# A change to a kernel

A Trainium2 kernel in raw Bass. Each change is traced through the code before it is run; then its result is given, and at the end why.

## The inputs

From the reference program:

~~~python
kernel_name = 'mk_gnn_preln_d4_gnn_r8_35d8ca'
~~~

The reference program's inputs, by name, type and shape:

~~~text
x: float32 [12500, 64]
src: int32 [212500]
dst: int32 [212500]
edge_attr_32: float32 [212500, 32]
L0_gnn_Wh: float32 [4, 64, 64]
L0_gnn_weight: float32 [256, 64]
L1_gnn_W: float32 [64, 128]
L1_gnn_b: float32 [64]
L2_gnn_W1: float32 [64, 128]
L2_gnn_as1: float32 [8, 16]
L2_gnn_ad1: float32 [8, 16]
L2_gnn_b1: float32 [128]
L2_gnn_W2: float32 [128, 128]
L2_gnn_as2: float32 [8, 16]
L2_gnn_ad2: float32 [8, 16]
L2_gnn_b2: float32 [128]
L2_gnn_W3: float32 [128, 64]
L2_gnn_as3: float32 [1, 64]
L2_gnn_ad3: float32 [1, 64]
L2_gnn_b3: float32 [64]
L2_gnn_Wp: float32 [64, 64]
L2_gnn_bp: float32 [64]
L3_gnn_u: float32 [64]
L3_gnn_W1a: float32 [96, 128]
L3_gnn_b1a: float32 [128]
L3_gnn_W1b: float32 [128, 128]
L3_gnn_b1b: float32 [128]
L3_gnn_W1c: float32 [128, 64]
L3_gnn_b1c: float32 [64]
L3_gnn_W2a: float32 [129, 128]
L3_gnn_b2a: float32 [128]
L3_gnn_W2b: float32 [128, 64]
L3_gnn_b2b: float32 [64]
~~~

## The kernel

This version passes the check below. Parts that the changes do not touch are left out, as marked.

~~~python
from contextlib import ExitStack
import numpy as np
import concourse.bass as bass
from concourse import mybir
F32 = mybir.dt.float32
BF16 = mybir.dt.bfloat16
I32 = mybir.dt.int32
ALU = mybir.AluOpType
ACT = mybir.ActivationFunctionType
AX = mybir.AxisListType
P = 128
N = 12500
E = 212500
D = 64
# ... lines 15 to 17 left out
GT = 16
# ... lines 19 to 30 left out
QT = 4
QUADS = GT // QT
BANK = 512
CHUNK = NT // 7
SPAN = 7
SPANS = NT // SPAN
VALUES = SPAN * HEADS
ROUND = 1.5 * 2 ** 23
NEUTRAL = EP + T
CHUNKS = [slice(t, t + CHUNK) for t in range(0, NT, CHUNK)]
G4 = range(4)
B2 = range(2)
# ... lines 43 to 46 left out
class Tally:
    def __init__(self, ph, name, per_turn=0, inc=1, ahead=0):
        self.sem, self.per_turn, self.inc, self.ahead = ph.sem(name), per_turn, inc, ahead
    def at(self, it, n):
        return it * (self.per_turn * self.inc) + (n * self.inc + self.ahead)
# ... lines 52 to 65 left out
    def ps(self, name, shape, dt=F32):
        return self.stack.enter_context(self.nc.psum_tensor(f"{self.name}_{name}", shape, dt))
# ... lines 68 to 94 left out
def scatter(e, table, index, rows, bound=None):
# ... lines 96 to 121 left out
def spans_of(ts):
    return slice(ts.start // SPAN, ts.stop // SPAN)
# ... lines 124 to 136 left out
class Kernel:
# ... lines 138 to 172 left out
        ph = Phase(self.nc, "const")
# ... lines 174 to 193 left out
        ph.run(gpsimd=gpsimd, vector=vector)
# ... lines 195 to 201 left out
        both = ph.ps("d_ps", [P, BANK])
        ps, off_ps = both[:, 0:P], both[:, P:P + 1]
# ... lines 204 to 258 left out
    def first_pass(self, table, out, last):
        ph = Phase(self.nc, "e0")
        U = len(G4) * QUADS
        source, out_v = by_group(self.pairs_d), by_group(out)
        ends_v = last.rearrange("a (g t) c -> g a t c", t=GT)
        rows = self.edge_rows
        key = [ph.sb(f"key{k}", [P, GT]) for k in G4]
        got = [ph.sb(f"got{k}", [P, GT, D]) for k in G4]
        equal = [ph.sb(f"equal{k}", [P, GT, P]) for k in B2]
# ... lines 268 to 288 left out
        pick = [[ph.sb(f"pick{end}_{odd}", [P, P]) for odd in B2] for end in B2]
# ... lines 290 to 345 left out
        def at(q):
            return q // QUADS, slice((q % QUADS) * QT, (q % QUADS + 1) * QT)
# ... lines 348 to 418 left out
        def gpsimd(e):
            for end in B2:
                for odd in B2:
                    e.memset(pick[end][odd][:, :], 0.0).then_inc(pick_zero, 1)
            e.wait_ge(pick_zero, 4)
            for end in B2:
                for odd in B2:
                    e.affine_select(out=pick[end][odd][:, :], in_=pick[end][odd][:, :], compare_op=ALU.not_equal, fill=1.0,
                                    base=2 * HI * end - odd, pattern=[[1, P]], channel_multiplier=-2).then_inc(picked, 1)
# ... lines 428 to 461 left out
        def dve_equal(e, it, q):
# ... lines 463 to 468 left out
            e.tensor_tensor(equal[k % 2][:, tiles, :], ps_key[q % 2][:, :, :], over(key[buf(k)][:, tiles], P),
# ... lines 470 to 558 left out
        def act_copy(e, it, q):
# ... lines 560 to 562 left out
            e.activation(outs[k % 2][:, tiles, :], ps_sum[q % 2][:, :, 0:D], ACT.Copy).then_inc(copied.sem, 1)
# ... lines 564 to 569 left out
        def act_halve(e, it, q):
# ... lines 571 to 573 left out
            e.activation(equal_b[k % 2][:, tiles, :], equal[k % 2][:, tiles, :], ACT.Copy).then_inc(halved.sem, 1)
# ... lines 575 to 610 left out
        def pe_nodes(e, it, q):
            if in_last_turn(it) and q == U - 1:
                e.wait_ge(picked, 4)
                e.wait_ge(halves_in, 1)
                for end in B2:
                    for odd in B2:
                        last_i = e.matmul(ps_nodes[:, end, :], pick[end][odd][:, :], halves[:, end * LO + odd * P:end * LO + (odd + 1) * P],
                                          start=odd == 0, stop=odd == 1)
# ... lines 619 to 623 left out
        def pe_sums(e, it, q):
# ... lines 625 to 628 left out
            for i in range(QT):
                t = tiles.start + i
                last_i = e.matmul(ps_sum[q % 2][:, i, 0:D], equal[k % 2][:, t, :], got[buf(k)][:, t, :], start=True, stop=True)
# ... lines 632 to 638 left out
        ph.run(sync=sync, gpsimd=gpsimd, vector=vector, scalar=scalar, tensor=tensor)
    def sort(self):
        ph = Phase(self.nc, "sort0")
# ... lines 642 to 661 left out
        U = 2 * GT
# ... lines 663 to 677 left out
        moved = [Tally(ph, f"moved{k}", 1, GT * 32, ahead=16) for k in B2]
# ... lines 679 to 682 left out
        def sync(e):
            count_sync(e)
            with e.Fori(0, IT) as it:
                for k in B2:
                    e.wait_ge(filled.sem, filled.at(it, k - 1))
                    e.wait_ge(moved[k].sem, moved[k].at(it, 0))
# ... lines 689 to 692 left out
        def vector(e):
# ... lines 694 to 698 left out
            def values(it, s):
                k, t = divmod(s, GT)
# ... lines 701 to 706 left out
            def place(it, k):
                e.wait_ge(look_read.sem, look_read.at(it, (k + 1) * GT))
                e.wait_ge(moved[k].sem, moved[k].at(it, 0))
# ... lines 710 to 718 left out
            with e.Fori(0, IT) as it:
                for k in B2:
# ... lines 721 to 727 left out
                    e.wait_ge(moved[k].sem, moved[k].at(it, 0))
# ... lines 729 to 740 left out
                                                   num[k][:, a, 0, t:t + 1], None, ALU.is_equal)
                        last.then_inc(hotted.sem, 1)
                        if s % GT:
                            values(it, s - 1)
                    values(it, k * GT + GT - 1)
                    place(it, k)
            e.sem_inc(look_read.sem, GT)
        def tensor(e):
            count_tensor(e)
            e.wait_ge(known, 1)
            e.sem_inc(looked.sem, looked.ahead)
            e.sem_inc(updated.sem, updated.ahead)
            e.matmul(ps_table[:, 0:P], self.ident[:, :], self.start_pos[:, 0, :], start=True, stop=True).then_inc(first, 1)
            def spread(it, s):
                k, t = divmod(s, GT)
                if t == 0:
                    e.wait_ge(split.sem, split.at(it, k + 1))
                e.wait_ge(bc_read.sem, bc_read.at(it, s - 1))
                e.wait_ge(bc_seen.sem, bc_seen.at(it, s - 1))
                e.transpose(ps_hi[s % 2][:, 0:P], num[k][:, 0, 0, t:t + 1].to_broadcast([P, P]), self.ident[:, :])
                e.transpose(ps_bc[s % 2][:, 0:P], num[k][:, 2, 0, t:t + 1].to_broadcast([P, P]), self.ident[:, :]).then_inc(bcast.sem, 1)
            with e.Fori(0, IT) as it:
                for s in range(U):
                    if s % GT == 0:
                        spread(it, s)
                    if (s + 1) % GT:
                        spread(it, s + 1)
                    e.wait_ge(tabled.sem, tabled.at(it, s))
                    e.wait_ge(hotted.sem, hotted.at(it, s + 1))
                    e.matmul(ps_table[:, 0:P], hot[s % 2][:, 0, :], hot[s % 2][:, 1, :], start=False, stop=True,
                             skip_group_check=True).then_inc(updated.sem, 1)
                    e.wait_ge(hotted_t.sem, hotted_t.at(it, s + 1))
                    e.wait_ge(look_read.sem, look_read.at(it, s - 1))
                    e.matmul(ps_look[s % 2][:, 0:P], hot_t[s % 2][:, :], table[s % 2][:, :], start=True, stop=True).then_inc(looked.sem, 1)
        def scalar(e):
            e.sem_inc(bc_seen.sem, bc_seen.ahead)
            e.sem_inc(hotted_t.sem, hotted_t.ahead)
            e.wait_ge(first, 1)
            e.activation(table[0][:, :], ps_table[:, 0:P], ACT.Copy).then_inc(table0, 1)
            e.wait_ge(table0, 1)
            e.sem_inc(tabled.sem, tabled.ahead)
            e.wait_ge(ready, 1)
            def distance(it, s):
                e.wait_ge(bcast.sem, bcast.at(it, s + 1))
                e.wait_ge(hotted_t.sem, hotted_t.at(it, s - 1))
                e.activation(dist[s % 2][:, :], ps_hi[s % 2][:, 0:P], ACT.Abs, scale=-1.0, bias=self.iota_part[:, :]).then_inc(bc_seen.sem, 1)
            def one_hot_t(it, s):
                e.wait_ge(bc_seen.sem, bc_seen.at(it, s + 1))
                e.wait_ge(looked.sem, looked.at(it, s - 1))
                e.activation(hot_t[s % 2][:, :], dist[s % 2][:, :], ACT.Relu, scale=-1.0, bias=one[:, :]).then_inc(hotted_t.sem, 1)
            with e.Fori(0, IT) as it:
                for s in range(U):
                    if s % GT == 0:
                        distance(it, s)
                        one_hot_t(it, s)
                    if (s + 1) % GT:
                        distance(it, s + 1)
                    e.wait_ge(updated.sem, updated.at(it, s + 1))
                    e.activation(table[(s + 1) % 2][:, :], ps_table[:, 0:P], ACT.Copy).then_inc(tabled.sem, 1)
                    if (s + 1) % GT:
                        one_hot_t(it, s + 1)
        def gpsimd(e):
            e.wait_ge(self.attr_copied, 16)
            for k in B2:
                e.dma_start(ph.prime(), self.ident[0:16, 0:1]).then_inc(moved[k].sem, 16)
            with e.Fori(0, IT) as it:
                for k in B2:
                    e.wait_ge(filled.sem, filled.at(it, k + 1))
                    e.wait_ge(placed.sem, placed.at(it, k + 1))
                    e.sem_inc(turns, 1)
                    for t in range(GT):
                        if t and t % QT == 0:
                            e.wait_ge(look_read.sem, look_read.at(it, (k + 1) * GT + t - 2 * QT))
                            e.sem_inc(turns, 1)
                        scatter(e, self.pairs_d, dest[k][:, t:t + 1], pair[k][:, t, :]).then_inc(moved[k].sem, 16)
                        scatter(e, self.attr_d, dest[k][:, t:t + 1], attr[k][:, t, :]).then_inc(moved[k].sem, 16)
            for k in B2:
                e.wait_ge(moved[k].sem, moved[k].at(0, IT))
        ph.run(sync=sync, vector=vector, tensor=tensor, scalar=scalar, gpsimd=gpsimd, when=self.unsorted)
    def sort_rows(self):
# ... lines 821 to 827 stand in the diff
        num = [ph.sb(f"num{k}", [P, 3, GT]) for k in G4]
        equal = [ph.sb(f"equal{k}", [P, GT, P], BF16) for k in G4]
        value = [ph.sb(f"value{k}", [P, GT, 3 * D], BF16) for k in G4]
        rows = [ph.sb(f"rows{k}", [P, GT, 1 + D]) for k in G4]
        hot_hi = [self.feat[:, k * QT:(k + 1) * QT, 0:D].bitcast(BF16) for k in G4]
        hot_lo = [ph.sb(f"hot_lo{k}", [P, QT, P], BF16) for k in G4]
        hot_t = [ph.sb(f"hot_t{k}", [P, QT, P]) for k in G4]
        table = [ph.sb(f"table{k}", [P, P]) for k in G4]
        before = ph.sb("before", [P, QT, P])
        junk = [self.feat[:, k * QT:(k + 1) * QT, 0:D].bitcast(BF16) for k in range(2 * n4, 3 * n4)]
        junk_l = [ph.sb(f"junk_l{k}", [P, P]) for k in G4]
        rank, base = ([ph.sb(f"{name}{k}", [P, GT]) for k in G4] for name in ("rank", "base"))
        pos, dest = ([ph.sb(f"{name}{k}", [P, GT], I32) for k in G4] for name in ("pos", "dest"))
        tmp = [ph.sb(f"tmp{k}", [P, 2, GT], I32) for k in B2]
        one = ph.sb("one", [P, 1])
        dist, dist_h = ([self.feat[:, k * QT:(k + 1) * QT, 0:D].bitcast(BF16) for k in (first, first + 1)] for first in (n4, n4 + 2))
# ... lines 844 to 850 stand in the diff
        split = Tally(ph, "split", n4, ahead=n4)
        bcast = Tally(ph, "bcast", U)
        bc_read = Tally(ph, "bc_read", U, ahead=2)
        bc_seen = Tally(ph, "bc_seen", U, ahead=2)
        hotted_t = Tally(ph, "hotted_t", U, ahead=2)
        dist_made = Tally(ph, "dist_made", U * QT)
        hotted_hi = Tally(ph, "hotted_hi", U)
        hotted_lo = Tally(ph, "hotted_lo", U)
        looked = Tally(ph, "looked", U, ahead=4)
# ... lines 860 to 867 stand in the diff
        first, table0, ready, turns, tail_moved = (ph.sem(k) for k in ("first", "table0", "ready", "turns", "tail_moved"))
        spread = SpreadStarts(self, ph, 1, self.own_rows, self.values1, "own")
        TG = P // GT
        BLOCKS = NG // TG
        block_raw = [ph.sb(f"block_raw{k}", [P, TG, GT, 2], I32) for k in B2]
        block_key = [ph.sb(f"block_key{k}", [P, TG, GT]) for k in B2]
        block_line = [ph.sb(f"block_line{k}", [P, P]) for k in B2]
        block_link = [ph.sb(f"block_link{k}", [P, P], BF16) for k in B2]
        ahead_i, ahead_f = ph.sb("ahead_i", [P, BLOCKS], I32), ph.sb("ahead_f", [P, BLOCKS])
        block_key_made, block_up, block_down, block_linked, ahead_in, ahead_set, ahead_made = (
            ph.sem(k) for k in ("block_key_made", "block_up", "block_down", "block_linked", "ahead_in", "ahead_set", "ahead_made"))
        block_in, block_out = ([ph.sem(f"{name}{k}") for k in B2] for name in ("block_in", "block_out"))
        def at(q):
            k, i = divmod(q, QUADS)
            return k, range(i * QT, (i + 1) * QT)
        def stepped(e, *parts):
            far = max(reach for reach, part in parts)
            def step(it, s, end=None):
                for reach, part in parts:
                    if s + reach >= 0 and (end is None or s + reach < end):
                        part(e, it, s + reach)
            for s in range(-far, 0):
                step(0, s)
            with e.Fori(0, TURNS - 1) as it:
                for s in range(U):
                    step(it, s)
            for s in range(U):
                step(TURNS - 1, s, U)
        def block_load(e, b):
            e.dma_start(block_raw[b % 2][:, :, :, :].rearrange("p g t c -> p g (t c)"),
                        source[b * TG:(b + 1) * TG, :, :, :].rearrange("g p t c -> p g (t c)")).then_inc(block_in[b % 2], 16)
        def block_store(e, b):
            e.wait_ge(block_linked, 2 * (b + 1))
            e.dma_start(self.links_d[b * P:(b + 1) * P, :], block_link[b % 2][:, :]).then_inc(block_out[b % 2], 16)
        def block_numbers(e, b):
            e.wait_ge(block_in[b % 2], 16 * (b // 2 + 1))
            if b >= 2:
                e.wait_ge(block_up, b - 1)
            e.tensor_copy(block_key[b % 2][:, :, :], block_raw[b % 2][:, :, :, 0]).then_inc(block_key_made, 1)
        def block_turn(e, b):
            e.wait_ge(block_key_made, b + 1)
            if b >= 2:
                e.wait_ge(block_down, b - 1)
            e.transpose(ps_look[b % 2][:, 0, :], block_key[b % 2][:, :, :].rearrange("p g t -> p (g t)"), self.ident[:, :]).then_inc(block_up, 1)
        def block_copy(e, b):
            e.wait_ge(block_up, b + 1)
            if b >= 2:
                e.wait_ge(block_linked, 2 * (b - 1))
            e.activation(block_line[b % 2][:, :], ps_look[b % 2][:, 0, :], ACT.Copy).then_inc(block_down, 1)
        def block_links(e, b):
            e.wait_ge(block_down, b + 1)
            if b >= 2:
                e.wait_ge(block_out[b % 2], 16 * (b // 2))
            to, of = block_link[b % 2], block_line[b % 2]
            e.tensor_tensor(to[:, 1:P], of[:, 1:P], of[:, 0:P - 1], ALU.is_equal).then_inc(block_linked, 1)
            e.tensor_tensor(to[:, 0:1], of[:, 0:1], ahead_f[:, b:b + 1], ALU.is_equal).then_inc(block_linked, 1)
        def sync(e):
            e.wait_ge(ahead_set, 1)
            last_keys = self.tile_keys[0, :]
            e.dma_start(ahead_i[1:P, 0:1], last_keys[0:P - 1].rearrange("(q b) -> q b", b=1)).then_inc(ahead_in, 16)
            e.dma_start(ahead_i[:, 1:BLOCKS], last_keys[P - 1:T - 1].rearrange("(b q) -> q b", q=P)).then_inc(ahead_in, 16)
            for b in B2:
                block_load(e, b)
            for b in range(BLOCKS):
                if b + 2 < BLOCKS:
                    e.wait_ge(block_key_made, b + 1)
                    block_load(e, b + 2)
                block_store(e, b)
            for b in range(BLOCKS - 2, BLOCKS):
                e.wait_ge(block_out[b % 2], 16 * (b // 2 + 1))
            with e.Fori(0, TURNS) as it:
                for k in G4:
# ... lines 940 to 946 stand in the diff
            b, of = k % n4, raw[k % n4][:, :, 1]
            e.wait_ge(loaded[b].sem, loaded[b].at(it, 1 + k // n4))
            e.tensor_scalar(part[k % 2][:, 0], of, 7, None, ALU.logical_shift_right).then_inc(ints.sem, 1)
            e.tensor_scalar(part[k % 2][:, 1], of, P - 1, None, ALU.bitwise_and).then_inc(ints.sem, 1)
            e.wait_ge(ints.sem, ints.at(it, 2 * k + 2))
            e.tensor_copy(num[b][:, 0:2], part[k % 2][:, :, :])
            e.tensor_copy(num[b][:, 2], of).then_inc(split.sem, 1)
        def next_numbered(e, it, q):
            if q % QUADS == 0:
                numbered(e, it, q // QUADS)
        def dve_hot(e, it, q):
            k, tiles = at(q)
            e.wait_ge(split.sem, split.at(it, k + 1))
            e.wait_ge(updated.sem, updated.at(it, q - 3))
            e.wait_ge(look_read.sem, look_read.at(it, q - 3))
            for t in tiles:
                last = e.tensor_scalar(hot_lo[q % 4][:, t % QT, :], self.iota_free[:, :], num[k % n4][:, 1, t:t + 1], None, ALU.is_equal)
            last.then_inc(hotted_lo.sem, 1)
        def dve_hot_t(e, it, q):
            e.wait_ge(bc_seen.sem, bc_seen.at(it, q + 1))
            e.wait_ge(looked.sem, looked.at(it, q - 3))
            e.tensor_scalar(hot_t[q % 4][:, :, :], dist[q % 2][:, :, :], P / 2, None, ALU.is_lt).then_inc(hotted_t.sem, 1)
        def dve_rank(e, it, q):
            k, tiles = at(q)
            e.wait_ge(bcast.sem, bcast.at(it, q + 1))
            e.wait_ge(bc_read.sem, bc_read.at(it, q))
            for t in tiles:
                n = t % QT + 1
                last = e.scalar_tensor_tensor(junk[n - 1][:, 0:n, :], ps_bc[q % 2][:, 0:n, :], num[k % n4][:, 2, t:t + 1],
                                              before[:, QT - n:QT, :], ALU.is_equal, ALU.mult, accum_out=rank[k % n4][:, t:t + 1])
            last.then_inc(bc_read.sem, 1)
        def dve_base(e, it, q):
            k, tiles = at(q)
            e.wait_ge(looked.sem, looked.at(it, q + 1))
            e.wait_ge(hotted_lo.sem, hotted_lo.at(it, q + 1))
            e.wait_ge(look_read.sem, look_read.at(it, q))
            for t in tiles:
                last = e.tensor_tensor_reduce(out=junk_l[t % QT][:, :], in0=ps_look[q % 2][:, t % QT, :], in1=hot_lo[q % 4][:, t % QT, :],
                                              scale=1.0, scalar=0.0, op0=ALU.mult, op1=ALU.add, accum_out=base[k][:, t:t + 1])
            last.then_inc(look_read.sem, 1)
            if q % QUADS == QUADS - 1:
                place(e, it, k)
        def place(e, it, k):
            d, p, (t0, t1) = dest[k][:, :], pos[k][:, :], (tmp[k % 2][:, 0], tmp[k % 2][:, 1])
            e.wait_ge(look_read.sem, look_read.at(it, (k + 1) * QUADS))
            e.wait_ge(moved[k].sem, moved[k].at(it, 0))
            e.tensor_tensor(p, base[k][:, :], rank[k][:, :], ALU.add).then_inc(numbers.sem, 1)
            e.tensor_copy(rows[k][:, :, 0], num[k][:, 2])
            e.wait_ge(numbers.sem, numbers.at(it, 5 * k + 1))
            e.tensor_scalar(d, p, 0x7FFFFFFF ^ (GROUP - 1), None, ALU.bitwise_and).then_inc(numbers.sem, 1)
            e.tensor_scalar(t0, p, P - 1, 4, ALU.bitwise_and, ALU.logical_shift_left).then_inc(numbers.sem, 1)
            e.tensor_scalar(t1, p, 7, GT - 1, ALU.logical_shift_right, ALU.bitwise_and).then_inc(numbers.sem, 1)
            e.wait_ge(numbers.sem, numbers.at(it, 5 * k + 4))
            e.tensor_tensor(d, d, t0, ALU.bitwise_or).then_inc(numbers.sem, 1)
            e.wait_ge(numbers.sem, numbers.at(it, 5 * k + 5))
            e.tensor_tensor(d, d, t1, ALU.bitwise_or).then_inc(placed.sem, 1)
        def vector(e):
            e.sem_inc(split.sem, split.ahead)
            e.sem_inc(bc_read.sem, bc_read.ahead)
            e.sem_inc(look_read.sem, look_read.ahead)
            e.memset(one[:, :], 1.0).then_inc(ready, 1)
            e.memset(before[:, 0:QT - 1, :], 1.0).then_inc(ready, 1)
            e.tensor_copy(before[:, QT - 1, :], self.below[:, :]).then_inc(ready, 1)
            e.tensor_scalar(middle[:, :], self.iota_part[:, :], -float(P), (1.0 - P) / 2, ALU.mult, ALU.add).then_inc(ready, 1)
            e.sem_inc(hotted_t.sem, hotted_t.ahead)
            e.wait_ge(ready, 4)
            e.memset(ahead_i[:, :], 0).then_inc(ahead_set, 1)
            e.wait_ge(ahead_in, 32)
            e.tensor_copy(ahead_f[:, :], ahead_i[:, :]).then_inc(ahead_made, 1)
            e.wait_ge(ahead_made, 1)
            for b in range(BLOCKS + 1):
                if b < BLOCKS:
                    block_numbers(e, b)
                if b:
                    block_links(e, b - 1)
            stepped(e, (4, next_numbered), (3, dve_hot), (2, dve_hot_t), (2, dve_rank), (0, dve_base))
            e.sem_inc(look_read.sem, QUADS)
        def pe_spread(e, it, q):
            k, tiles = at(q)
            e.wait_ge(split.sem, split.at(it, k + 1))
            e.wait_ge(bc_read.sem, bc_read.at(it, q - 1))
            e.wait_ge(bc_seen.sem, bc_seen.at(it, q - 1))
            for t in tiles:
                last = e.transpose(ps_bc[q % 2][:, t % QT, :], num[k % n4][:, 2, t:t + 1].to_broadcast([P, P]), self.ident[:, :])
            last.then_inc(bcast.sem, 1)
        def pe_update(e, it, q):
            e.wait_ge(tabled.sem, tabled.at(it, q))
            e.wait_ge(hotted_lo.sem, hotted_lo.at(it, q + 1))
            e.wait_ge(hotted_hi.sem, hotted_hi.at(it, q + 1))
            for i in range(QT):
                last = e.matmul(ps_table[:, 0:P], hot_hi[q % 4][:, i, :], hot_lo[q % 4][:, i, :], start=False, stop=True,
                                skip_group_check=True)
            last.then_inc(updated.sem, 1)
        def pe_look(e, it, q):
            e.wait_ge(tabled.sem, tabled.at(it, q))
            e.wait_ge(hotted_t.sem, hotted_t.at(it, q + 1))
            e.wait_ge(look_read.sem, look_read.at(it, q - 1))
            for i in range(QT):
# ... lines 1045 to 1061 stand in the diff
            e.sem_inc(fills.sem, fills.ahead)
            e.matmul(ps_table[:, 0:P], self.ident[:, :], self.start_pos[:, 1, :], start=True, stop=True).then_inc(first, 1)
            for b in range(BLOCKS):
                block_turn(e, b)
            e.wait_ge(block_down, BLOCKS)
            stepped(e, (3, pe_spread), (2, pe_update), (1, pe_look), (0, pe_carry))
        def act_hot(e, it, q):
            k, tiles = at(q)
            e.wait_ge(split.sem, split.at(it, k + 1))
            for t in tiles:
                e.activation(dist_h[q % 2][:, t % QT, :], self.iota_free[:, :], ACT.Abs, scale=-1.0,
                             bias=num[k % n4][:, 0, t:t + 1]).then_inc(dist_made.sem, 1)
            e.wait_ge(dist_made.sem, dist_made.at(it, (q + 1) * QT))
            e.wait_ge(updated.sem, updated.at(it, q - 3))
            e.activation(hot_hi[q % 4][:, :, :], dist_h[q % 2][:, :, :], ACT.Relu, scale=-1.0, bias=one[:, :]).then_inc(hotted_hi.sem, 1)
        def act_hot_t(e, it, q):
            e.wait_ge(bcast.sem, bcast.at(it, q + 1))
            e.wait_ge(hotted_t.sem, hotted_t.at(it, q - 1))
            e.activation(dist[q % 2][:, :, :], ps_bc[q % 2][:, :, :], ACT.Abs, bias=middle[:, :]).then_inc(bc_seen.sem, 1)
        def act_table(e, it, q):
            e.wait_ge(updated.sem, updated.at(it, q + 1))
# ... lines 1083 to 1095 stand in the diff
            e.wait_ge(first, 1)
            e.activation(table[0][:, :], ps_table[:, 0:P], ACT.Copy).then_inc(table0, 1)
            e.wait_ge(table0, 1)
            e.sem_inc(tabled.sem, tabled.ahead)
            e.wait_ge(ready, 4)
            for b in range(BLOCKS):
                block_copy(e, b)
            stepped(e, (3, act_hot), (3, act_hot_t), (2, act_table), (0, act_carry))
        def gpsimd(e):
            for k in G4:
                e.dma_start(ph.prime(), self.ident[0:16, 0:1]).then_inc(moved[k].sem, 16)
# ... lines 1107 to 1113 stand in the diff
                if tiles < GT:
                    e.dma_start(by_group(self.sorted_rows)[it * n4 + k, :, tiles:, :], rows[k][:, tiles:, :]).then_inc(tail_moved, 16)
            with e.Fori(0, TURNS - 1) as it:
                for k in G4:
                    group(it, k, GT)
            for k in G4:
                group(TURNS - 1, k, REAL[k])
            for k in G4:
                e.wait_ge(moved[k].sem, moved[k].at(0, TURNS) - 16 * (GT - REAL[k]))
            e.wait_ge(tail_moved, 16 * sum(tiles < GT for tiles in REAL))
            spread.end(e)
        ph.run(sync=sync, vector=vector, tensor=tensor, scalar=scalar, gpsimd=gpsimd)
        self.own_kept.stack.close()
    def carried_pass(self, values, out, last):
        ph = Phase(self.nc, "e1")
        tiles_in = TileValues(self, ph, 1, self.table_p3, values)
        keys = TileKeys(self, ph, 1, by_group(self.sorted_rows), F32)
        group_f = ph.sb("group_f", [NG, GT])
        group_in, group_known = ph.sem("group_in"), ph.sem("group_known")
        n4 = len(G4)
        U = n4 * QUADS
        CUTS = 8
        rows_v, values_v, out_v = by_group(self.sorted_rows), by_group(values), by_group(out)
        ends_v = last.rearrange("a (g t) c -> g a t c", t=GT)
        rows = [ph.sb(f"rows{k}", [P, GT, 1 + D]) for k in G4]
        value = [ph.sb(f"value{k}", [P, GT, 3 * D], BF16) for k in G4]
        equal = [ph.sb(f"equal{k}", [P, QT, P], BF16) for k in range(U)]
        cut = [ph.sb(f"cut{k}", [P, 3, QT, D], BF16) for k in range(CUTS)]
        rest = [ph.sb(f"rest{k}", [P, QT, D]) for k in G4]
        outs = [ph.sb(f"outs{k}", [P, GT, D]) for k in G4]
        ps_key = [ph.ps(f"ps_key{k}", [P, QT, P]) for k in G4]
        ps_fill = [ph.ps(f"ps_fill{k}", [P, QT, P]) for k in B2]
        ps_sum = [ph.ps(f"ps_sum{k}", [P, QT, P]) for k in B2]
        loaded = [Tally(ph, f"loaded{k}", 1, 32) for k in G4]
        stored = [Tally(ph, f"stored{k}", 1, 48, ahead=48) for k in G4]
        spread = Tally(ph, "spread", U)
        equaled = Tally(ph, "equaled", U, ahead=n4)
        fills = Tally(ph, "fills", U, ahead=U)
        added = Tally(ph, "added", U, ahead=2)
        cut_1 = Tally(ph, "cut_1", U, ahead=U)
        relued = Tally(ph, "relued", U // 2)
        less_even = Tally(ph, "less_even", U // 2, ahead=U // 2)
        less_odd = Tally(ph, "less_odd", U // 2)
        cut_2 = Tally(ph, "cut_2", U)
        cut_3 = Tally(ph, "cut_3", U, ahead=n4)
        summed = Tally(ph, "summed", U, ahead=U)
        copied = Tally(ph, "copied", U, ahead=2)
        def place(q):
            k, i = divmod(q, QUADS)
            return k % n4, slice(i * QT, (i + 1) * QT), k // n4
        def stepped(e, *parts):
            def step(it, s, end=None):
                for reach, part in parts:
                    if s + reach >= 0 and (end is None or s + reach < end):
                        part(it, s + reach)
            for s in range(-max(reach for reach, part in parts), 0):
                step(0, s)
            with e.Fori(0, TURNS - 1) as it:
                for s in range(U):
                    step(it, s)
            for s in range(U):
                step(TURNS - 1, s, U)
        def sync(e):
            e.dma_start(group_f[:, :], rows_v[:, 0, :, 0]).then_inc(group_in, 16)
            tiles_in.sync(e)
            def load(it, k):
                g = bass.ds(it * n4 + k, 1)
                e.wait_ge(fills.sem, fills.at(it, (k + 1) * QUADS - U))
                e.dma_start(value[k][:, :, :], values_v[g, :, :, :].rearrange("g p t c -> (g p) t c")).then_inc(loaded[k].sem, 16)
                e.wait_ge(less_even.sem, less_even.at(it, ((k + 1) * QUADS - U) // 2))
                e.wait_ge(cut_1.sem, cut_1.at(it, (k + 1) * QUADS - U))
                e.dma_start(rows[k][:, :, :], rows_v[g, :, :, :].rearrange("g p t c -> (g p) t c")).then_inc(loaded[k].sem, 16)
            def store(it, k):
                g = bass.ds(it * n4 + k, 1)
                e.wait_ge(copied.sem, copied.at(it, (k + 1) * QUADS))
                e.dma_start(out_v[g, :, :, :].rearrange("g p t c -> (g p) t c"), outs[k][:, :, :]).then_inc(stored[k].sem, 16)
                for a in B2:
                    e.dma_start(ends_v[g, a, :, :], outs[k][a * (P - 1):a * (P - 1) + 1, :, :]).then_inc(stored[k].sem, 16)
            for k in G4:
                load(0, k)
# ... lines 1194 to 1202 left out
        def tensor(e):
# ... lines 1204 to 1211 left out
            def spread_rows(it, q):
# ... lines 1213 to 1215 left out
                for i in range(QT):
                    for a in range(3):
                        last_i = e.matmul(ps_fill[q % 2][:, i, 0:D], equal[q % U][:, i, :], value[k][:, tiles.start + i, a * D:(a + 1) * D],
                                          start=a == 0, stop=a == 2)
                last_i.then_inc(fills.sem, 1)
            def sums(it, q):
                e.wait_ge(cut_3.sem, cut_3.at(it, q + 1))
                e.wait_ge(copied.sem, copied.at(it, q - 1))
                for i in range(QT):
                    for a in range(3):
                        last_i = e.matmul(ps_sum[q % 2][:, i, 0:D], equal[q % U][:, i, :], cut[q % CUTS][:, a, i, :],
                                          start=a == 0, stop=a == 2)
                last_i.then_inc(summed.sem, 1)
            e.sem_inc(fills.sem, fills.ahead)
            e.sem_inc(summed.sem, summed.ahead)
            stepped(e, (8, spread_keys), (6, spread_rows), (0, sums))
        def vector(e):
            def compare(it, q):
# ... lines 1234 to 1236 left out
                e.tensor_tensor(equal[q % U][:, :, :], ps_key[q % 4][:, :, :], over(rows[k][:, tiles, 0], P), ALU.is_equal).then_inc(equaled.sem, 1)
            def add(it, q):
                k, tiles, _ = place(q)
                e.wait_ge(fills.sem, fills.at(it, q + 1))
                e.tensor_tensor(rows[k][:, tiles, 1:], ps_fill[q % 2][:, :, 0:D], rows[k][:, tiles, 1:], ALU.add).then_inc(added.sem, 1)
# ... lines 1242 to 1255 left out
        def scalar(e):
# ... lines 1257 to 1264 left out
            def second_part(it, q):
                less = less_odd if q % 2 else less_even
                e.wait_ge(less.sem, less.at(it, q // 2 + 1))
                e.activation(cut[q % CUTS][:, 1], rest[q % 4][:, :, :], ACT.Copy).then_inc(cut_2.sem, 1)
            def copy_sums(it, q):
# ... lines 1270 to 1272 left out
                e.activation(outs[k][:, tiles, :], ps_sum[q % 2][:, :, 0:D], ACT.Copy).then_inc(copied.sem, 1)
# ... lines 1274 to 1291 left out
        ph.run(sync=sync, tensor=tensor, vector=vector, scalar=scalar, gpsimd=gpsimd)
    def gat_pass(self, name, table, out, last, values, heads, ch):
        ph = Phase(self.nc, name)
        n4 = len(G4)
        U = n4 * QUADS
# ... lines 1297 to 1301 left out
        H = slice(0, heads)
        ends_v = last[:, N4:].rearrange("a (g t) c -> g a t c", t=GT)
        rows = self.edge_rows
        got = [ph.sb(f"got{k}", [P, GT, FG]) for k in G4]
        equal = [ph.sb(f"equal{k}", [P, QT, P]) for k in G4]
# ... lines 1307 to 1319 left out
        value = [held[:, k * GT * VALUES:(k + 1) * GT * VALUES].rearrange("p (a n) -> p a n", n=SPAN) for k in G4]
# ... lines 1321 to 1358 left out
        carried = Tally(ph, "carried", 3)
# ... lines 1360 to 1376 left out
        brought = [Tally(ph, f"brought{k}", 1, 16) for k in G4]
# ... lines 1378 to 1402 left out
        def at(q):
            return q // QUADS, slice((q % QUADS) * QT, (q % QUADS + 1) * QT)
# ... lines 1405 to 1408 left out
        def sync(e):
            def bring_value(g, k):
                e.dma_start(value[k].rearrange("p (t h) n -> p t (h n)", t=GT), values_v[g, :, :, :].rearrange("g p t c -> (g p) t c")).then_inc(loaded[k].sem, 16)
            def bring_equal(g, k):
                e.dma_start(equal_b[k][:, :, :], equal_v[g, :, :, :].rearrange("g p t c -> (g p) t c")).then_inc(brought[k].sem, 16)
# ... lines 1414 to 1473 left out
        def pe_sum(e, it, q):
# ... lines 1475 to 1478 left out
            for i in range(QT):
                t = tiles.start + i
                last_i = e.matmul(ps_sum[q % 2][:, i, 0:FG], equal[q % 4][:, i, :], got[k][:, t, :], start=True, stop=True)
# ... lines 1482 to 1488 left out
        def act_copy(e, it, q):
# ... lines 1490 to 1492 left out
            e.activation(outs[k % 2][:, tiles, 0:FG], ps_sum[q % 2][:, :, 0:FG], ACT.Copy).then_inc(copied.sem, 1)
# ... lines 1494 to 1507 left out
        def values_up(e, it, new, some):
            n = 2 * new + (some is late)
            e.wait_ge(filled.sem, filled.at(it, n))
            for i in some:
                last_i = e.transpose(ps_value[0:W, i - some[0], :], scores_of(value[buf(new)][:, :, i]), self.ident[:, :])
# ... lines 1513 to 1597 left out
        def act_equal(e, it, q):
            k, tiles = at(q)
            e.wait_ge(brought[buf(k)].sem, brought[buf(k)].at(it, 1 + k // n4))
            e.wait_ge(summed.sem, summed.at(it, q - 3))
            e.activation(equal[q % 4][:, :, :], equal_b[buf(k)][:, tiles, :], ACT.Copy).then_inc(equaled.sem, 1)
        def act_stage(e, it, new, mid, old):
# ... lines 1604 to 1608 left out
            if new is not None:
                e.wait_ge(key_up.sem, key_up.at(it, new + 1))
                e.wait_ge(masked.sem, masked.at(it, new - 1))
                e.activation(key_t[new % 2][0:W, :], up[new % 2][0:W, 0, :], ACT.Copy).then_inc(key_down.sem, 1)
            copy_and_equal(0)
            copy_and_equal(1)
            if mid is not None:
# ... lines 1616 to 1619 left out
                e.activation(got[buf(mid)][:, :, HF:FG], by_tile(up[mid % 2][:, 3, 0:W]), ACT.Copy).then_inc(weighed.sem, 1)
                free_out(e, it, mid)
                e.activation(outs[mid % 2][:, :, FG:FO], by_tile(up[mid % 2][:, 0, 0:W]), ACT.Copy).then_inc(m_kept.sem, 1)
            copy_and_equal(2)
            copy_and_equal(3)
        def pe_ends(e, it, b):
# ... lines 1626 to 1632 left out
            for slot, cols, f in ((0, slice(HF + heads, FO), heads), (1, slice(HF, HF + heads), heads), (2, slice(0, HF), HF)):
# ... lines 1634 to 1648 left out
        def act_ends(e, it):
            e.wait_ge(ends_up.sem, ends_up.at(it, 1))
            e.wait_ge(acc_summed.sem, acc_summed.at(it, 0))
            e.activation(m_t[:, :], fin_a[H, 0, 0:N4], ACT.Copy).then_inc(ends_down.sem, 1)
            e.activation(s_t[:, :], fin_a[H, 1, 0:N4], ACT.Copy).then_inc(ends_down.sem, 1)
            e.activation(acc_t[0:HF, :], fin_a[0:HF, 2, 0:N4], ACT.Copy).then_inc(ends_down.sem, 1)
# ... lines 1655 to 1660 left out
        def dve_maxima(e, it, b):
# ... lines 1662 to 1666 left out
            for r in (m_run[:, :], s_run[:, :], acc_run[0:HF, :]):
                e.tensor_copy(r[:, 0:1], r[:, N4:N4 + 1]).then_inc(carried.sem, 1)
            e.tensor_scalar(neg[:, :], chain[b][H, :], -1.0, BIG, ALU.add, ALU.mult).then_inc(negated.sem, 1)
            e.wait_ge(carried.sem, carried.at(it, 3))
# ... lines 1671 to 1795 left out
        ph.run(sync=sync, gpsimd=gpsimd, tensor=tensor, vector=vector, scalar=scalar)
    def attr_pass(self, name, table, out, weights, own_weights):
        ph = Phase(self.nc, name)
        n4, H, K = len(G4), 2 * D, D + DE
        U = n4 * QUADS
# ... lines 1801 to 1804 left out
        own_quads = [slice(t, min(t + QT, NT)) for t in range(0, NT, QT)]
# ... lines 1806 to 1810 left out
        rows = self.edge_rows
# ... lines 1812 to 1835 left out
        def at(q):
            k, i = divmod(q, QUADS)
            return k, slice(i * QT, (i + 1) * QT)
# ... lines 1839 to 1889 left out
        def act_own(e, b):
# ... lines 1891 to 1894 left out
            e.activation(h_t[b % 4][0:K2, 0:n, :], ps_first[b % 2][0:K2, 0:n, :], ACT.Copy).then_inc(own_down, 1)
# ... lines 1896 to 1934 left out
        def set_attrs(e, it, k):
            e.wait_ge(attrs_in[k % n4].sem, attrs_in[k % n4].at(it, 1 + k // n4))
            e.wait_ge(turned.sem, turned.at(it, (k + 1) * QUADS - U))
            e.activation(got[k % n4][:, :, D:K], attrs[k % n4][:, :, :], ACT.Copy).then_inc(attrs_set.sem, 1)
        def act_next_attrs(e, it, q):
            k, i = divmod(q, QUADS)
# ... lines 1941 to 1949 left out
        def act_copy(e, it, q):
# ... lines 1951 to 1953 left out
            e.activation(outs[k % 2][:, tiles, :], ps_back[q % 2][:, :, :], ACT.Copy).then_inc(copied.sem, 1)
# ... lines 1955 to 2014 left out
        ph.run(sync=sync, gpsimd=gpsimd, tensor=tensor, vector=vector, scalar=scalar)
    def finish_sums(self, name, s, out, last, FO, heads=0):
        HF = FO - 2 * heads
        ph = Phase(self.nc, name)
        rows = ph.sb("rows", [P, TB, FO])
# ... lines 2020 to 2022 left out
        ps = [ph.ps(f"ps{k}", [P, QT, P]) for k in range(8)]
# ... lines 2024 to 2028 left out
        if heads:
            H = slice(0, heads)
# ... lines 2031 to 2041 left out
            ins = [(m_t, slice(HF + heads, FO), heads), (s_t, slice(HF, HF + heads), heads), (acc_t, slice(0, HF), HF)]
        else:
            ins = [(acc_t, slice(0, FO), FO)]
# ... lines 2045 to 2096 left out
        def scalar(e):
            n = 0
            for to, cols, f in ins:
                for b0, m in quads:
                    n += 1
                    e.wait_ge(turned, n)
                    e.activation(to[0:f, b0 * P:(b0 + m) * P], ps[(n - 1) % NQ][0:f, 0:m, :].rearrange("p a b -> p (a b)"), ACT.Copy).then_inc(kept, 1)
            if heads:
# ... lines 2105 to 2109 left out
                e.activation(rows[:, :, HF + heads:FO], small[0], ACT.Copy).then_inc(m_in, 1)
                merge.scalar(e)
                e.wait_ge(s_up, 1)
                e.activation(rows[:, :, HF:HF + heads], small[1], ACT.Copy).then_inc(s_in, 1)
            for b0, m in quads:
                n += 1
                e.wait_ge(turned, n)
                e.activation(rows[:, b0:b0 + m, 0:F], ps[b0 // QT][:, 0:m, 0:F], ACT.Copy).then_inc(kept, 1)
# ... lines 2118 to 2162 left out
        ph.run(sync=sync, gpsimd=gpsimd if heads else None, tensor=tensor, vector=vector, scalar=scalar)
    def block0(self):
# ... lines 2165 to 2169 left out
        def upper_lower(a):
            return slice(a * D, (a + 1) * D)
        def every_second(t0, a, m):
            return slice(t0 + a, t0 + a + 2 * m - 1, 2)
        turned_h = Phase(self.nc, "b0t")
        h_t = turned_h.sb("h_t", [P, PAIRS, P])
        ph = Phase(self.nc, "b0a")
# ... lines 2177 to 2193 left out
        def turn(j, v):
            first = CHUNKS[j].start // 2 + QT * v
            return 2 * j + v, slice(first, min(first + QT, CHUNKS[j].stop // 2))
# ... lines 2197 to 2256 left out
        def scores(e, n):
            g, a = divmod(n, 2)
            j, d = divmod(g, DUALS)
# ... lines 2260 to 2270 left out
        def vector(e):
            e.wait_ge(x_in[0], 16)
            norm.vector(e, 0)
            for j in range(n_chunks):
                if j + 1 < n_chunks:
                    e.wait_ge(x_in[j + 1], 16)
                    norm.centre(e, j + 1)
                    products(e, j, slice(0, 3))
                    norm.variance(e, j + 1)
                    products(e, j, slice(3, 6))
                    norm.scale(e, j + 1)
                    products(e, j, slice(6, None))
                else:
                    in_order(e)
                    products(e, j, slice(0, None))
# ... lines 2286 to 2289 left out
        def scalar(e):
            def keep(j, v):
                u, pairs = turn(j, v)
                e.wait_ge(turned, u + 1)
                e.activation(h_t[:, pairs, :], ps_t[u % 2][:, 0:pairs.stop - pairs.start, :], ACT.Copy).then_inc(kept, 1)
# ... lines 2295 to 2302 left out
        ph.run(sync=sync, gpsimd=gpsimd, tensor=tensor, vector=vector, scalar=scalar)
        ph = Phase(self.nc, "b0b")
# ... lines 2305 to 2374 left out
        ph.run(sync=sync, gpsimd=gpsimd, tensor=tensor, vector=vector, scalar=scalar)
# ... lines 2376 to 2378 left out
        last = self.dram("last0", (2, T, D))
# ... lines 2380 to 2387 left out
        ph = Phase(self.nc, "b0c")
# ... lines 2389 to 2470 left out
        ph.run(sync=sync, gpsimd=gpsimd, tensor=tensor, vector=vector, scalar=scalar)
# ... lines 2472 to 2475 left out
        out, last = self.sums[1], self.dram("last1", (2, T, D))
# ... lines 2477 to 2479 left out
        ph = Phase(self.nc, "b1c")
# ... lines 2481 to 2520 left out
        ph.run(sync=sync, gpsimd=gpsimd, tensor=tensor, vector=vector, scalar=scalar)
# ... lines 2522 to 2525 left out
        out, last = self.shares[n - 1], self.dram(f"gat_last{n}", (2, len(G4) * GT + T, FO))
        self.gat_pass(f"eg{n}", table, out, last, self.values2, heads, ch)
        return out
    def gat_next(self, n, heads, ch, tables, out, next_heads, next_ch, after=None):
# ... lines 2530 to 2532 left out
        ph = Phase(self.nc, f"g{n}c")
# ... lines 2534 to 2568 left out
        ph.run(sync=sync, gpsimd=gpsimd, tensor=tensor, vector=vector, scalar=scalar)
# ... lines 2570 to 2574 left out
        for n, heads, ch, after in ((1, HEADS, CH, None), (2, 1, D, ins["L2_gnn_Wp"])):
# ... lines 2576 to 2590 left out
        ph = Phase(self.nc, "g3c")
# ... lines 2592 to 2658 left out
        ph.run(sync=sync, gpsimd=close.collect.gpsimd, tensor=tensor, vector=vector, scalar=scalar)
        out = self.sums[2]
        self.attr_pass("e3", table, out, (w_first, bias_a, w_mid, bias_b), (w_own, w_right, w_left, w_c_t, w_join, bias_e))
        ph = Phase(self.nc, "b3c")
# ... lines 2663 to 2689 left out
        ph.run(sync=sync, gpsimd=collect.gpsimd, tensor=tensor, vector=vector, scalar=scalar)
        kept.stack.close()
class Linear:
    def __init__(self, kn, ph, src, weight, cols, steps, ready=None):
# ... lines 2694 to 2699 left out
        self.batches = [slice(t, min(t + self.B, NT)) for t in range(0, NT, self.B)]
# ... lines 2701 to 2720 left out
    def scalar(self, e):
        for b, ts in enumerate(self.batches):
# ... lines 2723 to 2726 left out
            e.activation(self.src_t[b % 2][0:self.K, 0:n, :], self.ps_t[b % 2][0:self.K, 0:n, :], ACT.Copy).then_inc(self.kept, 1)
# ... lines 2728 to 2737 left out
class ChunkLinear:
    def __init__(self, kn, ph, name, src, weight, cols, steps, ready, bufs=(2, 2), keep=None, keep_as=ACT.Copy):
# ... lines 2740 to 2749 left out
    def batches(self, j):
        for i in range(self.per):
            t = CHUNKS[j].start + i * self.B
            yield j * self.per + i, slice(t, min(t + self.B, CHUNKS[j].stop))
# ... lines 2754 to 2777 left out
    def scalar(self, e, j, some=slice(0, None)):
# ... lines 2779 to 2793 left out
    def scalar_through(self, e, j, evacuate, some=slice(0, None)):
# ... lines 2795 to 2799 left out
        for i in list(range(len(todo) + 1))[some]:
            if i < len(todo):
                self.scalar(e, j, slice(i, i + 1))
# ... lines 2803 to 2807 left out
    def __init__(self, kn, ph, h=None):
# ... lines 2809 to 2929 left out
    def __init__(self, kn, ph, heads, ch, table, own, out, bias_row, ring=2):
# ... lines 2931 to 3001 left out
    def __init__(self, kn, ph, to, s, out, rows=None):
# ... lines 3003 to 3012 left out
    def __init__(self, kn, ph, s, rows, values, name="rows"):
        self.rows, self.values, self.start_row = rows, values, kn.start_row[:, s, :]
# ... lines 3015 to 3024 left out
        self.rows, self.values, self.group_row = rows, values, kn.group_row
# ... lines 3026 to 3058 left out
    def __init__(self, kn, ph, s, table, values, keys=None):
# ... lines 3060 to 3072 left out
        self.by_tile, self.last = ph.sb("key_by_tile", [NG, GT], dt), ph.sb("key_last", [P, T], dt)
# ... lines 3074 to 3090 left out
class GatOpen:
    def __init__(self, kn, ph, n, heads, ch, K, hid, ready, ring=None, after=None):
        self.kn, self.ins, self.n, self.heads, self.HF, self.K, self.hid, self.ring, self.after = kn, kn.ins, n, heads, heads * ch, K, hid, ring, after
# ... lines 3094 to 3106 left out
        self.tiles = TileValues(kn, ph, 0, self.own, kn.values2, keys=kn.group_of_tile)
# ... lines 3108 to 3156 left out
    def scalar(self, e, j):
# ... lines 3158 to 3166 left out
        def project(e, b, ts, k, ps):
            at = slice(ts.start - CHUNKS[j].start, ts.stop - CHUNKS[j].start)
            e.activation(self.hid(j)[:, at, :], ps[:, :, 0:FG], ACT.Copy).then_inc(out, 1)
            e.activation(dst_rows[:, at, :], ps[:, :, FG:FO], ACT.Copy).then_inc(out, 1)
        self.lin.scalar_through(e, j, project)
        self.lin.done(e, j)
        e.activation(self.dst[:, spans_of(CHUNKS[j]), 0:heads, :], by_span(dst_rows[:, :, :]).rearrange("p g n h -> p g h n"), ACT.Copy).then_inc(self.regrouped, 1)
# ... lines 3174 to 3218 left out
~~~

## The check

Each version is built for the chip and then run in the instruction-level simulator with its race detector on. The run must end, and the outputs must be finite and agree with the reference within bounds. A version can fail by a data race, a semaphore race, a deadlock, NaN or inf, wrong values, a read of memory that it has not written, or a refusal by the build. The simulator fills memory that was never written with NaN and refuses most reads of bytes that still belong to an earlier tile.

## Change 1, to the kernel above

~~~diff
--- before.py
+++ after.py
@@ -821,7 +821,6 @@
         ph = Phase(self.nc, "sort1")
         n4 = len(G4)
         U = n4 * QUADS
-        OCT = GT // 2
         source, equal_v, values_v = by_group(self.pairs_d), by_group(self.equal_d), by_group(self.values_q)
         raw = [ph.sb(f"raw{k}", [P, GT, 2], I32) for k in G4]
         part = [ph.sb(f"part{k}", [P, 2, GT], I32) for k in B2]
@@ -844,7 +843,7 @@
         middle = ph.sb("middle", [P, 1])
         ps_bc, ps_look = ([ph.ps(f"{name}{k}", [P, QT, P]) for k in B2] for name in ("ps_bc", "ps_look"))
         ps_table = ph.ps("ps_table", [P, BANK])
-        ps_fill = ph.ps("ps_fill", [P, OCT, D])
+        ps_fill = [ph.ps(f"ps_fill{k}", [P, 2 * QT, D]) for k in B2]
         loaded = [Tally(ph, f"loaded{k}", 1, 16) for k in G4]
         brought = [Tally(ph, f"brought{k}", 1, 32) for k in G4]
         ints = Tally(ph, "ints", 2 * n4)
@@ -860,8 +859,8 @@
         look_read = Tally(ph, "look_read", U, ahead=4)
         updated = Tally(ph, "updated", U, ahead=4)
         tabled = Tally(ph, "tabled", U, ahead=1)
-        fills = Tally(ph, "fills", 2 * n4, ahead=2 * n4)
-        carried = Tally(ph, "carried", 2 * n4, ahead=1)
+        fills = Tally(ph, "fills", U, ahead=U)
+        carried = Tally(ph, "carried", U, ahead=2)
         numbers = Tally(ph, "numbers", 5 * n4)
         placed = Tally(ph, "placed", n4)
         moved = [Tally(ph, f"moved{k}", 1, GT * 16, ahead=16) for k in G4]
@@ -940,7 +939,7 @@
                     g = bass.ds(it * n4 + k, 1)
                     e.wait_ge(split.sem, split.at(it, k + 1 - n4))
                     e.dma_start(raw[k][:, :, :], source[g, :, :, :].rearrange("g p t c -> (g p) t c")).then_inc(loaded[k].sem, 16)
-                    e.wait_ge(fills.sem, fills.at(it, (k + 1 - n4) * 2))
+                    e.wait_ge(fills.sem, fills.at(it, (k + 1 - n4) * QUADS))
                     e.dma_start(equal[k][:, :, :], equal_v[g, :, :, :].rearrange("g p t c -> (g p) t c")).then_inc(brought[k].sem, 16)
                     e.dma_start(value[k][:, :, :], values_v[g, :, :, :].rearrange("g p t c -> (g p) t c")).then_inc(brought[k].sem, 16)
         def numbered(e, it, k):
@@ -1045,17 +1044,14 @@
                 last = e.matmul(ps_look[q % 2][:, i, :], hot_t[q % 4][:, i, :], table[q % 4][:, :], start=True, stop=True)
             last.then_inc(looked.sem, 1)
         def pe_carry(e, it, q):
-            o, odd = divmod(q, 2)
-            if odd:
-                k = o // 2
-                e.wait_ge(brought[k].sem, brought[k].at(it, 1))
-                e.wait_ge(carried.sem, carried.at(it, o))
-                for i in range(OCT):
-                    t = (o % 2) * OCT + i
-                    for a in range(3):
-                        last = e.matmul(ps_fill[:, i, :], equal[k][:, t, :], value[k][:, t, a * D:(a + 1) * D],
-                                        start=a == 0, stop=a == 2)
-                last.then_inc(fills.sem, 1)
+            k, tiles = at(q)
+            e.wait_ge(brought[k].sem, brought[k].at(it, 1))
+            e.wait_ge(carried.sem, carried.at(it, q - 1))
+            for t in tiles:
+                for a in range(3):
+                    last = e.matmul(ps_fill[q % 2][:, t % QT, :], equal[k][:, t, :], value[k][:, t, a * D:(a + 1) * D],
+                                    start=a == 0, stop=a == 2)
+            last.then_inc(fills.sem, 1)
         def tensor(e):
             e.sem_inc(looked.sem, looked.ahead)
             e.sem_inc(updated.sem, updated.ahead)
@@ -1083,13 +1079,11 @@
             e.wait_ge(looked.sem, looked.at(it, q - 2))
             e.activation(table[(q + 1) % 4][:, :], ps_table[:, 0:P], ACT.Copy).then_inc(tabled.sem, 1)
         def act_carry(e, it, q):
-            o, odd = divmod(q, 2)
-            if odd:
-                k, i = divmod(o, 2)
-                e.wait_ge(fills.sem, fills.at(it, o + 1))
-                if i == 0:
-                    e.wait_ge(moved[k].sem, moved[k].at(it, 0))
-                e.activation(rows[k][:, i * OCT:(i + 1) * OCT, 1:], ps_fill[:, :, :], ACT.Copy).then_inc(carried.sem, 1)
+            k, tiles = at(q)
+            e.wait_ge(fills.sem, fills.at(it, q + 1))
+            if q % QUADS == 0:
+                e.wait_ge(moved[k].sem, moved[k].at(it, 0))
+            e.activation(rows[k][:, slice(tiles.start, tiles.stop), 1:], ps_fill[q % 2][:, 0:QT, :], ACT.Copy).then_inc(carried.sem, 1)
         def scalar(e):
             e.sem_inc(bc_seen.sem, bc_seen.ahead)
             e.sem_inc(carried.sem, carried.ahead)
@@ -1107,7 +1101,7 @@
             spread.gpsimd(e, lambda e, j: None)
             def group(it, k, tiles):
                 e.wait_ge(placed.sem, placed.at(it, k + 1))
-                e.wait_ge(carried.sem, carried.at(it, (k + 1) * 2))
+                e.wait_ge(carried.sem, carried.at(it, (k + 1) * QUADS))
                 e.sem_inc(turns, 1)
                 for t in range(tiles):
                     scatter(e, self.sorted_rows, dest[k][:, t:t + 1], rows[k][:, t, :]).then_inc(moved[k].sem, 16)
~~~

### Trace

1. The diff, hunk by hunk.
 - `OCT` is removed.
 - `ps_fill` changes from one `[P, OCT, D]` PSUM tensor to two `[P, 2 * QT, D]` tensors.
 - `fills` changes from 8 per turn, ahead 8, to `U` per turn, ahead `U`. `carried` changes from 8 per turn, ahead 1, to `U` per turn, ahead 2.
 - sync's reload wait on `fills` changes from `(k + 1 - n4) * 2` to `* QUADS`.
 - `pe_carry` runs on every q, one quad of tiles into `ps_fill[q % 2]`, and waits for `carried.at(it, q - 1)`.
 - `act_carry` runs on every q, copies `ps_fill[q % 2][:, 0:QT, :]` into a quad of `rows[k]`, and waits for `moved[k]` at the first quad.
 - `group` on gpsimd waits for `carried.at(it, (k + 1) * QUADS)`.

2. Constants. GT = 16, QT = 4, QUADS = 4, n4 = 4, U = 16. `Tally.at(it, n)` is `it * per_turn * inc + n * inc + ahead`. So `fills.at(it, n)` = 16·it + n + 16 and `carried.at(it, n)` = 16·it + n + 2.

3. PSUM space and bank boundaries. One `ps_fill` is 8 × 64 × 4 = 2048 bytes per partition, exactly one 2 KiB bank, so the two never share a bank. `ps_bc` and `ps_look` are 4 × 128 × 4 = 2048 bytes each, two of each, and `ps_table` is 2048 bytes. The sum is 2 + 2 + 1 + 2 = 7 banks of 8. Does `SpreadStarts(self, ph, ...)` or `own_kept` hold more than one bank? Their constructors are left out. The methods called on the spread in the printed code here are `spread.gpsimd` and `spread.end(e)` from gpsimd, and the Trainium skill's PSUM page says GpSimd and DMA cannot touch PSUM, but sync, PE or ACT lines for it cannot be excluded from unprinted text. The printed `tensor`, `vector` and `scalar` bodies of this phase name no spread method. Nothing printed takes the eighth bank, so space closes on the printed lines.

4. Leftover users of removed names. `OCT` was used in the `ps_fill` shape, `pe_carry` and `act_carry`; all three are rewritten. `ps_fill` without an index has no user left in the phase. `o` and `odd` go with their bodies. In `act_carry`, `tiles` is `range(i * QT, (i + 1) * QT)`; it has `.start` and `.stop`, so `slice(tiles.start, tiles.stop)` is a legal index.

5. Operands of the matmul. Output `ps_fill[q % 2][:, t % QT, :]` is [128, 64] fp32 in one bank. `equal[k][:, t, :]` is bf16 [128, 128] and `value[k][:, t, a * D:(a + 1) * D]` is bf16 [128, 64]. For q = 5, `at` gives k = 1 and tiles 4..7, so slots 0..3; for q = 15, k = 3 and tiles 12..15, slots 0..3. The carry part has reach 0, so q stays in 0..15 and k in 0..3; no `% n4` is missing. Over one turn the quads cover all 64 tiles once, as the octets did.

6. Accumulation in a bank. Each slot issues a = 0, 1, 2 consecutively with `start=a == 0`. The start of slot 1 clears the bank's written bits, but slot 0 has already had its third matmul, and the data stays. The Trainium skill's PSUM page says `first_mm` clears bits and not data, and that matmuls land in issue order. No group is reopened, so the four results hold.

7. PE overwriting a bank that ACT still reads. PE waits for `carried.at(it, q - 1)`.
 - it = 0: q = 0 waits for 1 and q = 1 for 2; the ahead of 2 satisfies both, and both banks are fresh.
 - q = 2 waits for 3, which is 2 plus the copy of q = 0, the last reader of bank 0.
 - q = 9 waits for 10, eight copies, through q = 7, the last reader of bank 1.
 - it = 1, q = 0 waits for 17, fifteen copies, through q = 14 of turn 0; q = 1 waits for 18, through q = 15.
 - The last turn follows the same formula.
 While PE writes q + 1, ACT reads q in the other bank, so no collision arises. This ordering closes.

8. ACT reading before PE has written. `fills.at(it, q + 1)` is 17 at it = 0, q = 0: ahead 16 plus the first fill. `last.then_inc(fills.sem, 1)` sits on the twelfth matmul of the quad, and matmuls complete in order per the Trainium skill's TensorE page. The copied region `0:QT` is exactly the slots written; slots 4..7 are never written and never read, so no NaN enters. Source and target are both [128, 4, 64].

9. Reload of `equal[k]` and `value[k]`. Sync waits for `fills.at(it, (k + 1 - n4) * QUADS)`. At it = 0 the values are 4, 8, 12, 16, all met by the single ahead increment. At it = 1, k = 0 it is 16 - 12 + 16 = 20, meaning four quads of turn 0 finished, all of group 0's reads. At it = 1, k = 3 it is 32, all sixteen. PE then waits for `brought[k].at(it, 1)` = 32·it + 32, both DMAs complete. Both loads for turn it + 1 follow that fills wait, and turn it's fills need turn it's loads, so the two loads of one turn cannot be mistaken for the next turn's.

10. Is `rows[k]` overwritten while scatters still read it? At q = 4k ACT waits for `moved[k].at(it, 0)` = 256·it + 16: the prime plus sixteen scatters of every earlier turn. Quads 4k + 1..4k + 3 follow on the same in-order sequencer. The earlier copies, at q < 4k, go to other `rows`. The slots of column 0 belong to `place`, and `1:` leaves them alone.

11. Are scatters fed before all copies land? `group` waits for `carried.at(it, (k + 1) * QUADS)`: at it = 0, k = 0 it is 6, ahead 2 plus four copies; at k = 3 it is 18, all sixteen. At the last turn the tail DMA from `rows[k][:, tiles:, :]` follows the same wait. With the ahead raised to 2, both consumers use the formula containing it, so no stale literal remains. `e.sem_inc(carried.sem, carried.ahead)` and `e.sem_inc(fills.sem, fills.ahead)` pick up the new values.

12. Can the denser schedule deadlock? At step s PE does spread(s+3), update(s+2), look(s+1), carry(s); ACT does hot(s+3), hot_t(s+3), table(s+2), carry(s). PE carry(s) needs ACT carry(s-2), from ACT step s-2. ACT carry(s) needs PE carry(s), same step, whose PE predecessors include update(s+2), which needs `tabled.at(it, q)`, that is table(s+1), from ACT step s-1. ACT step s-1 in turn needs only PE carry(s-1) and update(s+1), both in PE step s-1. Every edge goes back a step or from ACT to the same PE step, with none returning from that PE step to the same ACT step.

13. The `moved` wait now comes at q = 4k rather than 4k + 1, one step earlier. It needs gpsimd's `group(it - 1, k)`, which needs `placed` from `dve_base` at q = 4k + 3 of the previous turn, thirteen steps back, and `carried` of the same quads. ACT passed those copies earlier in its own order. DVE step 4k + 3 needs ACT only for `bc_seen` up to two quads ahead, done earlier. No cycle forms. The prologue steps with s < 0 skip the carry because `s + reach >= 0` fails, and the epilogue runs q = 0..15 in full.

14. Semaphore producers: `fills` is raised only by PE and `carried` only by ACT, each in queue order, so each count names one set of completions.

15. Weighing. No fault appears in counts, shapes, banks or engine order. The riskiest new access is PE's write into `ps_fill[q % 2]` against the ACT read two quads earlier; `e.wait_ge(carried.sem, carried.at(it, q - 1))` with `ahead=2` closes it. The only residue is the unprinted PSUM use of `SpreadStarts` and `own_kept` against the one spare bank. The forecast is a pass.

Verdict before the run: it passes the check (chance of passing: 95 in 100).

### Result

The version passed the check. It also gave the right result on a Trainium2 chip.

## Why change 1 passed

A near version failed with a data race:

~~~text
PsumBankConflict: PSUM bank conflict (core 0): PE WRITE(sort1_ps_fill) and the earlier Activation READ(sort1_ps_fill) both use PSUM bank 5, partitions 0-31, and nothing orders them: the earlier instruction is Activation instruction #3463 and engine PE is only synchronized with Activation instructions through #3462.
Prior Instruction I-9450 : ACT Activation wait:S[sort1_moved0]>=R[Activation_tmp_9447] out=[dt.float32@sort1_rows0_set+1:[[1040, 128], [65, 4], [1, 64]]] in=[dt.float32@sort1_ps_fill_set:[[512, 128], [1, 256]], 0, 1, 0] func=ActivationFunctionType.Copy  update:S[sort1_carried]++1
[cut]
~~~

From that version to this one:

~~~diff
--- before.py
+++ after.py
@@ -844,5 +844,5 @@
         ps_bc, ps_look = ([ph.ps(f"{name}{k}", [P, QT, P]) for k in B2] for name in ("ps_bc", "ps_look"))
         ps_table = ph.ps("ps_table", [P, BANK])
-        ps_fill = ph.ps("ps_fill", [P, 2, QT, D])
+        ps_fill = [ph.ps(f"ps_fill{k}", [P, 2 * QT, D]) for k in B2]
         loaded = [Tally(ph, f"loaded{k}", 1, 16) for k in G4]
         brought = [Tally(ph, f"brought{k}", 1, 32) for k in G4]
@@ -1050,5 +1050,5 @@
             for t in tiles:
                 for a in range(3):
-                    last = e.matmul(ps_fill[:, q % 2, t % QT, :], equal[k][:, t, :], value[k][:, t, a * D:(a + 1) * D],
+                    last = e.matmul(ps_fill[q % 2][:, t % QT, :], equal[k][:, t, :], value[k][:, t, a * D:(a + 1) * D],
                                     start=a == 0, stop=a == 2)
             last.then_inc(fills.sem, 1)
@@ -1084,5 +1084,5 @@
             if q % QUADS == 0:
                 e.wait_ge(moved[k].sem, moved[k].at(it, 0))
-            e.activation(rows[k][:, slice(tiles.start, tiles.stop), 1:], ps_fill[:, q % 2, :, :], ACT.Copy).then_inc(carried.sem, 1)
+            e.activation(rows[k][:, slice(tiles.start, tiles.stop), 1:], ps_fill[q % 2][:, 0:QT, :], ACT.Copy).then_inc(carried.sem, 1)
         def scalar(e):
             e.sem_inc(bc_seen.sem, bc_seen.ahead)
~~~

The risky place is the new overlap: PE fills quad q while ACT may still be copying quad q - 1. `e.wait_ge(carried.sem, carried.at(it, q - 1))` with `ahead=2` orders PE only after the copy of q - 2, so it protects reuse of the same buffer and leaves the copy of q - 1 unordered. What makes that legal is `ps_fill = [ph.ps(f"ps_fill{k}", [P, 2 * QT, D]) for k in B2]`: 8 × 64 × 4 = 2048 bytes each, one whole bank per parity.

The near version had the same wait, but `[P, 2, QT, D]` put both halves, 1024 bytes each, in one bank. Its message names PE writing and ACT reading `sort1_ps_fill` in bank 5, with PE synchronized through #3462 and the read being #3463, one Activation instruction short. The printed read starts at offset 0, covers 256 elements, and writes `sort1_rows0` after a `sort1_moved0` wait, so it is the copy of quad 0's half. The PE write is likely quad 1's; its operands are cut. The halves are disjoint in bytes, yet the message reports a conflict, and the Trainium skill's PSUM page states the rule: two engines must be kept apart by bank and quadrant, not by address. Separate banks satisfy it. The octet version had one buffer, but `carried.at(it, o)` with `ahead=1` made PE wait for the preceding copy.

The trace in hindsight. The forecast was right. Steps 3 and 7 decided it: two full banks, and PE in one while ACT reads the other. Step 12 is false in "ACT step s-1 in turn needs only PE carry(s-1) and update(s+1)": that step also runs `act_hot_t` for quad s + 2, which waits for `bcast` from PE's spread of s + 2, `act_table` waits for `looked`, and `split` and `moved` come from other engines. That spread is in PE step s - 1, so the conclusion against a cycle stands. Step 3 rested on left-out lines for the PSUM use of `SpreadStarts` and `own_kept`; the build settles that the space suffices. The run also settles that no deadlock arose in the tested schedule.

To carry over. When one PSUM buffer is split so that an engine fills one half while another drains the other, check that the halves lie in different banks: a wait that reaches back two uses orders the same half, not its neighbour in the bank.
